# A change to a kernel

A Trainium2 kernel in Tile for eight cores. Each change is traced through the code before it is run; then its result is given, and at the end why.

## The inputs

From the reference program:

~~~python
kernel_name = 'mk_pixart_resid_d1_seqx_r8_8ba66b'
~~~

The reference program's inputs, by name, type and shape, before any split over the cores:

~~~text
x: bfloat16 [128, 64, 128]
cond_1024: bfloat16 [128, 128]
ctx_1024: bfloat16 [128, 64, 128]
L0_xcond_attn1_wq: bfloat16 [128, 1024]
L0_xcond_attn1_wk: bfloat16 [128, 1024]
L0_xcond_attn1_wv: bfloat16 [128, 1024]
L0_xcond_attn1_wo: bfloat16 [1024, 128]
L0_xcond_attn1_bo: bfloat16 [128]
L0_xcond_attn2_wq: bfloat16 [128, 1024]
L0_xcond_attn2_wk: bfloat16 [128, 1024]
L0_xcond_attn2_wv: bfloat16 [128, 1024]
L0_xcond_attn2_wo: bfloat16 [1024, 128]
L0_xcond_attn2_bo: bfloat16 [128]
L0_xcond_ff_w1: bfloat16 [128, 1024]
L0_xcond_ff_b1: bfloat16 [1024]
L0_xcond_ff_w2: bfloat16 [512, 128]
L0_xcond_ff_b2: bfloat16 [128]
L0_xcond_norm1_w: bfloat16 [128, 256]
L0_xcond_norm1_b: bfloat16 [256]
L0_xcond_norm2_w: bfloat16 [128, 256]
L0_xcond_norm2_b: bfloat16 [256]
L0_xcond_norm3_w: bfloat16 [128, 256]
L0_xcond_norm3_b: bfloat16 [256]
L0_ffn_wqkv: bfloat16 [24, 128]
L0_ffn_w1: bfloat16 [8, 704, 128]
L0_ffn_w2: bfloat16 [8, 128, 352]
~~~

## The kernel

This version passes the check below.

~~~python
import numpy as np
import concourse.bass as bass
import concourse.tile as tile
from concourse import mybir
from concourse.kernels.custom_comms import mesh
dt = mybir.dt
A = mybir.AluOpType
AF = mybir.ActivationFunctionType
AX = mybir.AxisListType
F32, F32R, F16, BF16, U32 = dt.float32, dt.float32r, dt.float16, dt.bfloat16, dt.uint32
NG, NE, NF = 4, 8, 352
EPS = 1e-5
WARM = 7
START, START1, START2, START3, MSTART = 3, 6, 10, 8, 16
ZMIN, ZMAX = 1e-20, 1e30
FO = (0, 128, 224)
def input_shard_spec():
    s = (("core_a", "core_b", "hbm"), None, None)
    return {"x": s, "ctx_1024": s, "cond_1024": s[:2]}
def kernel(tc, ins, outs):
    nc = tc.nc
    out = outs[0]
    W = {k[len("L0_xcond_"):]: v for k, v in ins.items() if k.startswith("L0_xcond_")}
    x, cond, ctx = ins["x"], ins["cond_1024"], ins["ctx_1024"]
    xf = x[:, :, :].rearrange("b s d -> (b s) d")
    cf = ctx[:, :, :].rearrange("b s d -> (b s) d")
    import contextlib
    st = contextlib.ExitStack()
    with st:
        cp = st.enter_context(tc.tile_pool(name="const", bufs=1))
        gp = st.enter_context(tc.tile_pool(name="grp", bufs=2))
        sp = st.enter_context(tc.tile_pool(name="small", bufs=3))
        pp = st.enter_context(tc.tile_pool(name="ps", bufs=8, space=bass.MemoryType.PSUM))
        BANKS = {'ye': 1, 'ps': 7}
        KIND = {"s": "moe", "ag": "moe", "z": "ye", "ye": "ye", "bad": "ye", "nT": "side", "m": "side", "sb": "side"}
        def psum(name="ps"):
            k = KIND.get(name, "ps")
            k = k if k in BANKS else "ps"
            return pp.tile([128, 512], F32, name=name, tag=k, bufs=BANKS[k])
        def const(shape, dtype, name):
            return cp.tile(shape, dtype, name=name)
        x0 = const([128, 8, 128], BF16, "x0")
        xr = xf.rearrange("(t p) d -> p t d", p=128)
        nc.sync.dma_start(out=x0[:, :2], in_=xr[:, :2])
        condT = const([128, 16], BF16, "condT")
        nc.scalar.dma_start_transpose(out=condT[:], in_=cond[:, :])
        def wload(name, eng, shape=None, ap=None):
            t = const(shape or [128, 1024], BF16, name)
            eng.dma_start(out=t[:], in_=ap if ap is not None else W[name][:, :])
            return t
        nw, nb, wts, rows = {}, {}, {}, {}
        def load_norm(i, eng):
            nw[i] = wload(f"norm{i}_w", eng, [128, 256])
            nb[i] = wload(f"norm{i}_b", eng, [128, 2], W[f"norm{i}_b"][:].rearrange("(h p) -> p h", p=128))
        def load_row(nm, eng):
            rows[nm] = const([128, 128], BF16, "r" + nm)
            eng.dma_start(out=rows[nm][:], in_=W[nm][:].partition_broadcast(128))
        nw[1] = wload("norm1_w", nc.sync, [128, 256])
        nb[1] = wload("norm1_b", nc.scalar, [128, 2], W["norm1_b"][:].rearrange("(h p) -> p h", p=128))
        wvr = gp.tile([128, 2, 1024], BF16, name="wvr", tag="P")
        def load_attn(i, what):
            for c in what:
                if c == "v":
                    nc.sync.dma_start(out=wvr[:, i - 1], in_=W[f"attn{i}_wv"][:, :])
                elif c == "o":
                    wts["o", i] = wload(f"attn{i}_wo", nc.sync, [128, 8, 128], W[f"attn{i}_wo"][:, :].rearrange("(hp p) d -> p hp d", p=128))
                else:
                    wts[c, i] = wload(f"attn{i}_w{c}", nc.sync)
        load_attn(1, "k")
        load_attn(1, "q")
        load_attn(1, "v")
        nc.scalar.dma_start(out=x0[:, 2:], in_=xr[:, 2:])
        ctxT = const([128, 1024], BF16, "ctxT")
        KB = [const([128, 2, 8, 2, 64, 4], BF16, "KB0")]
        VB = [const([128, 2, 2, 4, 2, 64, 4], BF16, "VB0")]
        K2B = [KB[0][:, i].bitcast(F16) for i in range(2)]
        V2B = [VB[0][:, i].bitcast(F16) for i in range(2)]
        flat = lambda t: t[:].rearrange("p a b c k d -> p (a b c k d)").bitcast(F32)
        flat7 = lambda t: t[:].rearrange("p a b c d k e -> p (a b c d k e)").bitcast(F32)
        mhalf = const([128, 4], F32, "mhalf")
        nc.gpsimd.memset(mhalf[:], -0.5)
        io = sp.tile([128, 128], dt.int32, name="io", tag="ic", bufs=2)
        nc.gpsimd.iota(io[:], pattern=[[1, 128]], base=0, channel_multiplier=-1)
        ip = const([128, 1], dt.int32, "ip")
        nc.gpsimd.iota(ip[:], pattern=[[0, 1]], base=0, channel_multiplier=1)
        ic = sp.tile([128, 128], dt.int32, name="ic", tag="ic", bufs=2)
        nc.gpsimd.iota(ic[:], pattern=[[1, 128]], base=0, channel_multiplier=0)
        nc.vector.memset(flat(KB[0])[:, :2048], 0.0)
        ident = const([128, 128], F32, "ident")
        nc.vector.tensor_scalar(ident[:], io[:], 0, None, A.is_equal)
        nc.gpsimd.memset(flat(KB[0])[:, 2048:], 0.0)
        for i in range(WARM):
            wps = psum("warm")
            nc.tensor.matmul(wps[:], lhsT=KB[0][:, 0, 0].rearrange("p a k b -> p (a k b)")[:, :128],
                             rhs=KB[0][:, 0, 0].rearrange("p a k b -> p (a k b)"), start=True, stop=True)
        emb = {}
        def make_emb(i):
            if i > 1:
                yield
            ps = psum()
            for h in range(2):
                nc.tensor.matmul(ps[:, h * 16:h * 16 + 16], lhsT=nw[i][:, h * 128:h * 128 + 128], rhs=condT[:], start=True, stop=True)
            e = const([128, 2, 16], F32, f"emb{i}")
            b1 = const([128, 2], F32, f"embb{i}")
            nc.gpsimd.tensor_copy(b1[:], nb[i][:])
            nc.gpsimd.tensor_scalar(b1[:, 0:1], b1[:, 0:1], 1.0, None, A.add)
            for h in range(2):
                nc.vector.tensor_scalar(e[:, h, :], ps[:, h * 16:h * 16 + 16], b1[:, h:h + 1], None, A.add)
            emb[i] = e
            yield
        xl = const([128, 8, 128], F32, "xl")
        def ln_stats(src, n=2):
            mv = sp.tile([128, n, 2], F32, name="mv", tag=f"mv{n}", bufs=6 if n == 2 else 2)
            for i in range(n):
                s6 = sp.tile([128, 6], F32, name="s6", tag="s6")
                nc.vector.bn_stats(s6[:], src(i))
                nc.vector.bn_aggr(mv[:, i, :], s6[:])
            return mv
        def power(mv, mul, add, name):
            n = mv.shape[1]
            ve = sp.tile([128, n], F32, name="ve", tag=f"ve{n}", bufs=3 if n == 2 else 1)
            nc.gpsimd.tensor_scalar(ve[:], mv[:, :, 1], mul, add, A.mult, A.add)
            rs = sp.tile([128, n], F32, name=name, tag=f"{name}{n}", bufs=3 if n == 2 else 1)
            nc.gpsimd.tensor_tensor(rs[:], ve[:], mhalf[:, :n], A.pow)
            return rs
        def normed(i, src, mv, rs, name):
            n = sp.tile([128, 128], F32, name=name, tag="nrm", bufs=4)
            nc.vector.tensor_scalar(n[:], src, mv[:, i, 0:1], rs[:, i:i + 1], A.subtract, A.mult)
            return n
        def transpose2(tiles):
            ps = psum("nT")
            for i, n in enumerate(tiles):
                nc.tensor.transpose(ps[:, i * 128:(i + 1) * 128], n[:], ident[:])
            return ps
        def adaln(g, which, ps):
            e = emb[which]
            sc = e[:, 0, g * 4:g * 4 + 4]
            sh = e[:, 1, g * 4:g * 4 + 4]
            v = lambda ap: ap.rearrange("p (b q) -> p b q", b=4)
            t1 = sp.tile([128, 256], F32, name="t1", tag="t1", bufs=2)
            nc.vector.tensor_tensor(v(t1[:]), v(ps[:, :256]), sc[:, :, None].to_broadcast([128, 4, 64]), A.mult)
            t2 = sp.tile([128, 256], F32, name="t2", tag="t2", bufs=2)
            nc.gpsimd.tensor_tensor(v(t2[:]), v(t1[:]), sh[:, :, None].to_broadcast([128, 4, 64]), A.add)
            hT = gp.tile([128, 2, 256], BF16, name="hT", tag="hT", bufs=4)
            st8["hT", which, g] = hT
            yield
            nc.scalar.copy(hT[:, 0, :], t2[:])
            nc.gpsimd.tensor_tensor(hT[:, 1, :], t2[:], hT[:, 0, :], A.subtract)
        def split(dst_hi, dst_lo, ps):
            nc.scalar.copy(dst_hi, ps)
            nc.vector.tensor_tensor(dst_lo, ps, dst_hi, A.subtract)
        def two(ap):
            return ap.rearrange("p (c q) -> p c q", c=2)
        wvp = {}
        def permute_wv(i, eng):
            wvp[i] = const([128, 2, 2, 64, 4], BF16, f"wvp{i}")
            wr = wvr[:, i - 1].rearrange("d (b a h x) -> d h b x a", b=2, a=4, h=2)
            for h2 in range(2):
                for hb in range(2):
                    eng.tensor_copy(wvp[i][:, h2, hb], wr[:, h2, hb])
        def wv_half(i, h2):
            return wvp[i][:, h2].rearrange("d b x a -> d (b x a)")
        def kperm(ap):
            return ap.rearrange("p c k b -> p c b k")
        def stat(ap):
            return ap.rearrange("p s k -> p (s k)")
        def residual_bias(g, row, extra=None):
            r = sp.tile([128, 2, 128], F32, name="resb", tag="resb", bufs=3)
            for i in range(2):
                t = g * 2 + i
                nc.gpsimd.tensor_tensor(r[:, i, :], xl[:, t, :], rows[row][:], A.add)
                if extra is not None:
                    nc.gpsimd.tensor_tensor(r[:, i, :], r[:, i, :], extra[:, t, :], A.add)
            return r
        st8 = {}
        late = []
        def flush():
            while late:
                late.pop()()
        def ln1(g):
            t0 = g * 2
            mv = ln_stats(lambda i: x0[:, t0 + i, :])
            r2 = power(mv, 1.0 + EPS, EPS * EPS, "r2")
            yield
            ns = [normed(i, x0[:, t0 + i, :], mv, r2, "n1") for i in range(2)]
            yield
            yield from adaln(g, 1, transpose2(ns))
            st8["mv", g] = mv
        def ln1b(g):
            t0 = g * 2
            mv = st8["mv", g]
            rs = power(mv, 1.0, EPS, "rs")
            yield
            for i in range(2):
                nc.gpsimd.tensor_scalar(xl[:, t0 + i, :], x0[:, t0 + i, :], mv[:, i, 0:1], rs[:, i:i + 1], A.subtract, A.mult)
            st8["res", 1, g] = residual_bias(g, "attn1_bo")
        def lnx(which, row, extra=None):
            def f(g):
                t0 = g * 2
                mv = ln_stats(lambda i: xl[:, t0 + i, :])
                rs = power(mv, 1.0, EPS, "rs")
                yield
                ns = [normed(i, xl[:, t0 + i, :], mv, rs, "n2") for i in range(2)]
                yield
                yield from adaln(g, which, transpose2(ns))
                yield
                st8["res", which, g] = residual_bias(g, row, extra)
            return f
        def kq(which, g):
            one = which == 1
            dt_ = BF16 if one else F16
            n = 2 if one else 1
            Q = gp.tile([128, n, 8, 256], dt_, name="Q", tag="Q")
            Ks = gp.tile([128, n, 8, 64, 4], dt_, name="Ks", tag="Ks", bufs=1)
            kb, vb = (KB[0], VB[0]) if one else (K2B[g % 2], V2B[g % 2])
            st8["qkv", which, g] = (Q, kb, vb)
            for dst, w in ((Ks, wts["k", which]), (Q, wts["q", which])):
                if dst is Q or one:
                    hT = st8["hT", which, g]
                    rhs = [hT[:, 0, :], hT[:, 1, :]]
                else:
                    rhs = [ctxT[:, g * 256:g * 256 + 256]]
                for c in range(4):
                    ps = psum("qk")
                    for k in range(2):
                        hp = 2 * c + k
                        for r, x_ in enumerate(rhs):
                            nc.tensor.matmul(ps[:, k * 256:(k + 1) * 256], lhsT=w[:, hp * 128:(hp + 1) * 128], rhs=x_,
                                             start=(r == 0), stop=(r == len(rhs) - 1))
                    parts = [dst[:, hl, 2 * c:2 * c + 2] for hl in range(n)]
                    src = two(ps[:])
                    if dst is Ks:
                        parts = [kperm(p) for p in parts]
                        src = ps[:].rearrange("p (c b k) -> p c b k", c=2, b=4)
                    if one:
                        split(*parts, src)
                    else:
                        nc.scalar.copy(parts[0], src)
                    if dst is Ks and c == 3:
                        for hl in range(n):
                            for h2 in range(2):
                                pr = slice(h2 * 64, h2 * 64 + 64)
                                nc.sync.dma_start(out=kb[pr, hl, :, h2] if one else kb[pr, :, h2], in_=Ks[pr, hl])
                    yield
        def vv(which, g):
            one = which == 1
            n = 2 if one else 1
            Vs = gp.tile([128, n, 2, 2, 2, 256], BF16 if one else F16, name="Vs", tag="Vs", bufs=1)
            vb = st8["qkv", which, g][2]
            for h2 in range(2):
                for i in range(2):
                    ps = psum("v")
                    for hl in range(n):
                        l = st8["hT", 1, g][:, hl, i * 128:(i + 1) * 128] if one else ctxT[:, g * 256 + i * 128:g * 256 + i * 128 + 128]
                        nc.tensor.matmul(ps[:], lhsT=l, rhs=wv_half(which, h2), start=(hl == 0), stop=(hl == n - 1))
                    if one:
                        split(Vs[:, 0, h2, i], Vs[:, 1, h2, i], two(ps[:]))
                    else:
                        nc.scalar.copy(Vs[:, 0, h2, i], two(ps[:]))
                    yield
            def place():
                for j in range(2):
                    for h2 in range(2):
                        for hl in range(n):
                            dst = vb[h2 * 64:h2 * 64 + 64, hl, j, :, h2] if one else vb[h2 * 64:h2 * 64 + 64, j, :, h2]
                            nc.sync.dma_start(out=dst.rearrange("p c x a -> p c (x a)"),
                                              in_=Vs[j * 64:j * 64 + 64, hl, h2].rearrange("p i c x -> p (i c) x"))
            late.append(place)
        fin = const([128, 1032], BF16, "fin")
        fo = lambda t: slice(t * 128 + (8 if t > 1 else 0), t * 128 + (136 if t > 1 else 128))
        onesb = const([128, 1], BF16, "onesb")
        nc.gpsimd.memset(onesb[:], 1.0)
        def score(which, g, j):
            Q, kb, vb = st8["qkv", which, g]
            s = psum("s")
            b = slice(j * 64, j * 64 + 64)
            for hp in range(8):
                o = s[:, hp * 64:(hp + 1) * 64]
                if which == 1:
                    for n, (a, c) in enumerate(((0, 0), (0, 1), (1, 0))):
                        nc.tensor.matmul(o, lhsT=stat(kb[:, a, hp, :, :, j]), rhs=Q[:, c, hp, b], start=(n == 0), stop=(n == 2))
                else:
                    nc.tensor.matmul(o, lhsT=stat(kb[:, hp, :, :, j]), rhs=Q[:, 0, hp, b], start=True, stop=True)
            return s
        def pv(which, g, j, P):
            Q, kb, vb = st8["qkv", which, g]
            o = psum("o")
            for hp in range(8):
                rhs = P[:, j, hp * 64:(hp + 1) * 64]
                dst = o[:, hp * 64:(hp + 1) * 64]
                if which == 1:
                    for hl in range(2):
                        nc.tensor.matmul(dst, lhsT=stat(vb[:, hl, j % 2, j // 2 * 2 + hp // 4, :, :, hp % 4]), rhs=rhs, start=(hl == 0), stop=(hl == 1))
                else:
                    nc.tensor.matmul(dst, lhsT=stat(vb[:, j % 2, j // 2 * 2 + hp // 4, :, :, hp % 4]), rhs=rhs, start=True, stop=True)
            return o
        zr = const([128, 8, 32], F32, "zr")
        st8["exact"] = False
        def subtract_max(s, d):
            nc.vector.tensor_copy(d, s[:])
            mb = psum("mb")
            for c in range(4):
                cs = slice(c * 128, c * 128 + 128)
                tp = psum("tp")
                nc.tensor.transpose(tp[:, :128], d[:, cs], ident[:])
                m2 = sp.tile([128, 2], F32, name="m2", tag="ve2")
                nc.vector.tensor_reduce(m2[:], tp[:, :128].rearrange("p (s k) -> p s k", s=2), AX.X, A.max)
                mw = sp.tile([128, 128], F32, name="mw", tag="nrm", bufs=4)
                nc.vector.tensor_copy(mw[:].rearrange("p (s k) -> p s k", s=2), m2[:, :, None].to_broadcast([128, 2, 64]))
                nc.tensor.matmul(mb[:, cs], lhsT=mw[:], rhs=ident[:], start=True, stop=True)
            nc.vector.tensor_tensor(d, d, mb[:], A.subtract)
            return d
        def check_sums():
            z = zr[:].rearrange("p i c -> p (i c)")
            lim = sp.tile([128, 2], F32, name="lim", tag="lim", bufs=1)
            nc.vector.tensor_reduce(lim[:, 0:1], z, AX.X, A.max)
            nc.vector.tensor_reduce(lim[:, 1:2], z, AX.X, A.min)
            ok = sp.tile([128, 2], F32, name="ok", tag="ok", bufs=1)
            nc.gpsimd.tensor_scalar(ok[:, 0:1], lim[:, 0:1], ZMAX, None, A.is_le)
            nc.gpsimd.tensor_scalar(ok[:, 1:2], lim[:, 1:2], ZMIN, None, A.is_ge)
            nc.gpsimd.tensor_tensor(ok[:, 0:1], ok[:, 0:1], ok[:, 1:2], A.mult)
            nc.gpsimd.tensor_scalar(fin[:, 256:264], ok[:, 0:1].to_broadcast([128, 8]), -1.0, 1.0, A.mult, A.add)
        def any_bad():
            ps = psum("bad")
            nc.tensor.matmul(ps[:1, :64], lhsT=onesb[:], rhs=allf[0][:, :, 256:264], start=True, stop=True)
            s_ = sp.tile([1, 1], F32, name="bs", tag="bs", bufs=1)
            nc.vector.tensor_reduce(s_[:], ps[:1, :64], AX.X, A.add)
            bi = sp.tile([1, 1], dt.int32, name="bi", tag="bi", bufs=1)
            nc.vector.tensor_scalar(bi[:], s_[:], 0.0, None, A.is_gt)
            return bi
        def scores(which, g, idx):
            e = gp.tile([128, 4, 512], F32R, name="e", tag="e")
            st8["e", which, g] = e
            exact = st8["exact"]
            zps = psum("z")
            def zmm(j):
                nc.tensor.matmul(zps[:], lhsT=selz[:, j, :], rhs=e[:, j, :], start=(j == 0), stop=(j == 3))
            for j in range(4):
                s = score(which, g, j)
                src = subtract_max(s, e[:, j, :].bitcast(F32)) if exact else s[:]
                nc.scalar.activation(e[:, j, :], src, AF.Exp, scale=0.125)
                if j:
                    zmm(j - 1)
                yield
            zmm(3)
            zs = sp.tile([8, 512], F32, name="zs", tag="zs", bufs=1)
            nc.scalar.copy(zs[:], zps[:8, :])
            nc.sync.dma_start(out=zr[:, idx, :], in_=zs[:].rearrange("r (c x) -> r c x", c=16))
            yield
        def values(which, g, idx):
            e = st8["e", which, g]
            zf = sp.tile([128, 32], F32, name="zf", tag="zf", bufs=2)
            zi = sp.tile([128, 2, 32], F32R, name="zi", tag="zi", bufs=2)
            nc.vector.reciprocal(zf[:], zr[:, idx, :])
            nc.vector.tensor_copy(zi[:, 0], zf[:])
            nc.vector.tensor_tensor(zi[:, 1], zf[:], zi[:, 0].bitcast(F32), A.subtract)
            r = rz[idx % 2]
            for h in range(2):
                nc.sync.dma_start(out=r[h * 8:h * 8 + 8, :].bitcast(F32).rearrange("r (c x) -> r c x", c=16), in_=zi[:, h].bitcast(F32))
            yield
            P = gp.tile([128, 4, 512], F16, name="P", tag="P")
            OT = gp.tile([128, 2, 8, 256], BF16, name="OT", tag="OT")
            def norm(j):
                rb = psum("rb")
                nc.tensor.matmul(rb[:], lhsT=selb[:, j, :], rhs=r[:], start=True, stop=True)
                nc.vector.tensor_tensor(P[:, j, :], e[:, j, :].bitcast(F32), rb[:], A.mult)
            def value(j):
                o = pv(which, g, j, P)
                ov = o[:].rearrange("p (h q) -> p h q", h=8)
                split(OT[:, 0, :, j * 64:j * 64 + 64], OT[:, 1, :, j * 64:j * 64 + 64], ov)
            def proj(i):
                ps = psum("y")
                w = wts["o", which]
                for hp in range(8):
                    for hl in range(2):
                        nc.tensor.matmul(ps[:, :128], lhsT=OT[:, hl, hp, i * 128:(i + 1) * 128], rhs=w[:, hp, :],
                                         start=(hp == 0 and hl == 0), stop=(hp == 7 and hl == 1))
                nc.vector.tensor_tensor(xl[:, g * 2 + i, :], ps[:, :128], st8["res", which, g][:, i, :], A.add)
            norm(0)
            norm(1)
            yield
            value(0)
            norm(2)
            yield
            value(1)
            norm(3)
            yield
            value(2)
            proj(0)
            yield
            value(3)
            yield
            proj(1)
        def ffn(g):
            t0 = g * 2
            hT, res = st8["hT", 3, g], st8["res", 3, g]
            Fh = gp.tile([128, 2, 4, 256], BF16, name="Fh", tag="P")
            ups, gls, fs = {}, {}, {}
            for s_ in range(6):
                c = s_
                if c < 4:
                    ps = ups[c] = psum("u")
                    for k in (1, 0):
                        for hl in range(2):
                            nc.tensor.matmul(ps[:, k * 256:(k + 1) * 256], lhsT=wts["ff1"][:, (k * 4 + c) * 128:(k * 4 + c + 1) * 128], rhs=hT[:, hl, :],
                                             start=(hl == 0), stop=(hl == 1))
                    gls[c] = sp.tile([128, 256], F32, name="gl", tag="gl", bufs=4)
                    nc.scalar.activation(gls[c][:], ps[:, 256:], AF.Gelu, bias=wts["fb"][:, 4 + c:5 + c])
                c = s_ - 2
                if 0 <= c < 4:
                    nc.scalar.copy(Fh[:, 0, c, :], fs[c][:])
                    (nc.gpsimd if c % 2 else nc.vector).tensor_tensor(Fh[:, 1, c, :], fs[c][:], Fh[:, 0, c, :], A.subtract)
                c = s_ - 1
                if 0 <= c < 4:
                    fs[c] = sp.tile([128, 256], F32, name="f32", tag="f32", bufs=4)
                    nc.vector.scalar_tensor_tensor(fs[c][:], ups[c][:, :256], wts["fb"][:, c:c + 1], gls[c][:], A.add, A.mult)
                yield
            for i in range(2):
                ps = psum("y")
                for c in range(4):
                    for hl in range(2):
                        nc.tensor.matmul(ps[:, :128], lhsT=Fh[:, hl, c, i * 128:(i + 1) * 128], rhs=wts["ff2"][:, c, :],
                                         start=(c == 0 and hl == 0), stop=(c == 3 and hl == 1))
                nc.vector.tensor_tensor(xl[:, t0 + i, :], ps[:, :128], res[:, i, :], A.add)
                yield
        hN = const([128, 2, 1024], BF16, "hN")
        sw = const([128, 8, 8], F16, "sw")
        def gate(h):
            t0, n = h * 4, 4
            mv = ln_stats(lambda i: xl[:, t0 + i, :], n)
            rs = power(mv, 1.0, EPS, "rs")
            yield
            ns = [normed(i, xl[:, t0 + i, :], mv, rs, "n4") for i in range(n)]
            yield
            gs = slice(h * 512, h * 512 + 512)
            ps = transpose2(ns)
            split(hN[:, 0, gs], hN[:, 1, gs], ps[:])
            yield
            mp = psum("m")
            for i in range(n):
                for hl in range(2):
                    nc.tensor.matmul(mp[:, i * 32:i * 32 + 32], lhsT=hN[:, hl, (t0 + i) * 128:(t0 + i) * 128 + 128], rhs=wts["wg"][:],
                                     start=(hl == 0), stop=(hl == 1))
            m = sp.tile([128, n, 32], F32, name="m", tag="m", bufs=1)
            nc.vector.tensor_copy(m[:], mp[:, :n * 32].rearrange("p (i c) -> p i c", i=n))
            yield
            B4 = [128, n, 8, 8]
            t4 = lambda nm: sp.tile(B4, F32, name=nm, tag="g" + nm, bufs=1)
            t3 = lambda nm, k, d=F32: sp.tile([128, n, k], d, name=nm, tag="g" + nm, bufs=1)
            pr, tn, dn = t4("pr"), t4("tn"), t4("dn")
            q, k_ = m[:, :, 0:8][:, :, :, None].to_broadcast(B4), m[:, :, 8:16][:, :, None, :].to_broadcast(B4)
            nc.gpsimd.tensor_tensor(pr[:], q, k_, A.mult)
            mx = t3("mx", 8)
            nc.vector.tensor_reduce(mx[:], pr[:], AX.X, A.max)
            yield
            nc.gpsimd.tensor_tensor(pr[:], pr[:], mx[:, :, :, None].to_broadcast(B4), A.subtract)
            nc.scalar.activation(tn[:], pr[:], AF.Tanh, scale=0.5)
            yield
            nc.gpsimd.tensor_scalar(dn[:], tn[:], -1.0, 1.0, A.mult, A.add)
            nc.vector.reciprocal(dn[:], dn[:])
            nc.vector.scalar_tensor_tensor(tn[:], tn[:], 1.0, dn[:], A.add, A.mult)
            yield
            nc.gpsimd.tensor_tensor(dn[:], tn[:], m[:, :, 24:32][:, :, None, :].to_broadcast(B4), A.mult)
            zz = t3("zz", 16)
            nc.vector.tensor_reduce(zz[:, :, :8], tn[:], AX.X, A.add)
            nc.vector.reciprocal(zz[:, :, :8], zz[:, :, :8])
            yield
            nc.vector.tensor_reduce(zz[:, :, 8:], dn[:], AX.X, A.add)
            lg = t3("lg", 8)
            nc.vector.tensor_tensor(lg[:], zz[:, :, :8], zz[:, :, 8:], A.mult)
            m8, i8 = t3("m8", 8), t3("i8", 8, U32)
            for i in range(n):
                nc.vector.max(m8[:, i], lg[:, i])
            for i in range(n):
                nc.vector.max_index(i8[:, i], m8[:, i], lg[:, i])
            yield
            i8f, sc = t3("i8f", 2), t3("sc", 2)
            nc.gpsimd.tensor_tensor(sc[:, :, 0], m8[:, :, 0], m8[:, :, 1], A.subtract)
            nc.scalar.activation(sc[:, :, 1], sc[:, :, 0], AF.Tanh, scale=0.5)
            nc.gpsimd.tensor_copy(i8f[:], i8[:, :, :2])
            s1 = sp.tile([128, n, 2, 8], F32, name="s1", tag="s1", bufs=1)
            nc.vector.tensor_tensor(s1[:], icf[:, None, None, :8].to_broadcast([128, n, 2, 8]), i8f[:, :, :, None].to_broadcast([128, n, 2, 8]), A.is_equal)
            yield
            nc.gpsimd.tensor_scalar(sc[:, :, 0], sc[:, :, 1], 0.5, 0.5, A.mult, A.add)
            nc.gpsimd.tensor_scalar(sc[:, :, 1], sc[:, :, 1], -0.5, 0.5, A.mult, A.add)
            nc.gpsimd.tensor_tensor(s1[:], s1[:], sc[:, :, :, None].to_broadcast([128, n, 2, 8]), A.mult)
            nc.gpsimd.tensor_tensor(sw[:, t0:t0 + n, :], s1[:, :, 0, :], s1[:, :, 1, :], A.add)
            yield
        def scaled(g):
            t0 = g * 2
            gs = slice(g * 256, g * 256 + 256)
            hs = gp.tile([128, 8, 256], BF16, name="hs", tag=("Q", "Q", "OT", "OT")[g])
            for e in range(0, NE, 2):
                ps = psum("sb")
                for k in range(2):
                    for i in range(2):
                        nc.tensor.matmul(ps[:, k * 256 + i * 128:k * 256 + i * 128 + 128],
                                         lhsT=sw[:, t0 + i, e + k:e + k + 1].to_broadcast([128, 128]), rhs=identb[:], start=True, stop=True)
                sb = sp.tile([128, 512], F16, name="sb", tag="sb", bufs=2)
                nc.scalar.copy(sb[:], ps[:])
                nc.vector.tensor_tensor(hs[:, e:e + 2, :], two(sb[:]), hN[:, 0, gs][:, None, :].to_broadcast([128, 2, 256]), A.mult)
                yield
            st8["hs", g] = hs
        def moe(g):
            gs = slice(g * 256, g * 256 + 256)
            py = psum("ye")
            def down(e, Hs):
                for i in range(2):
                    for c in range(3):
                        nc.tensor.matmul(py[:, i * 128:(i + 1) * 128], lhsT=Hs[:, c, i * 128:(i + 1) * 128],
                                         rhs=wts["w2"][:, c, e * 128:(e + 1) * 128],
                                         start=(e == 0 and i == 0 and c == 0), stop=(e == NE - 1 and i == 1 and c == 2))
            queue = []
            for e in range(NE):
                Hs = gp.tile([128, 3, 256], BF16, name="Hs", tag="Hs", bufs=3)
                for c in range(3):
                    ps = psum("ag")
                    for half, x_ in ((0, hN[:, 0, gs]), (1, st8["hs", g][:, e, :])):
                        o = e * 704 + half * 352 + FO[c]
                        nc.tensor.matmul(ps[:, half * 256:(half + 1) * 256], lhsT=wts["w1"][:, o:o + 128], rhs=x_, start=True, stop=True)
                    sa = sp.tile([128, 256], BF16, name="sa", tag="sa")
                    nc.scalar.activation(sa[:], ps[:, :256], AF.Silu)
                    nc.vector.tensor_tensor(Hs[:, c, :], ps[:, 256:], sa[:], A.mult)
                while queue:
                    down(*queue.pop(0))
                queue.append((e, Hs))
                yield
            down(*queue.pop(0))
            for i in range(2):
                t = g * 2 + i
                nc.vector.tensor_tensor(fin[:, fo(t)], py[:, i * 128:(i + 1) * 128], xl[:, t, :], A.add)
            yield
        of = out[:, :, :].rearrange("b s d -> (b s) d").rearrange("(r t p) d -> p r t d", r=8, t=8, p=128)
        kf = KB[0][:].rearrange("p a b c k d -> p (a b c k d)")
        vf = VB[0][:].rearrange("p a b c d k e -> p (a b c d k e)")
        allf = {g: (vf if g else kf)[:, o:o + 8 * n].rearrange("p (r f) -> p r f", r=8)
                for g, o, n in ((0, 0, 264), (1, 0, 256), (2, 2048, 256), (3, 4096, 256))}
        def send(g):
            a = allf[g]
            mesh.tile_mesh_allgather_device(tc, a, fin[:, g * 256 + 8 * (g > 0):g * 256 + 264], "R p f -> S p R f",
                                            replica_groups=[list(range(8))])
            for i in range(2):
                eng = nc.sync if i else nc.scalar
                eng.dma_start(out=of[:, :, 2 * g + i], in_=a[:, :, i * 128:(i + 1) * 128])
        def run(gen, n=10 ** 6):
            for _ in range(n):
                if next(gen, "end") == "end":
                    return
        def sel(part, icf=None):
            if part == 0:
                ipf = const([128, 1], F32, "ipf")
                nc.vector.tensor_copy(ipf[:], ip[:])
                icf = const([128, 128], F32, "icf")
                nc.vector.tensor_copy(icf[:], ic[:])
                ph = const([128, 1], F32, "ph")
                nc.vector.tensor_scalar(ph[:], ipf[:], 64.0, None, A.is_ge)
                for j in range(4):
                    pj = const([128, 1], F32, f"pj{j}")
                    nc.vector.tensor_scalar(pj[:], ph[:], float(2 * j), None, A.add)
                    nc.vector.tensor_scalar(selz[:, j, :], icf[:], pj[:, 0:1], None, A.is_equal)
                st8["ipf"] = ipf
                return icf
            i7 = sp.tile([128, 1], dt.int32, name="i7", tag="i7", bufs=1)
            nc.vector.tensor_scalar(i7[:], ip[:], 7, None, A.bitwise_and)
            ip7 = st8["ip7"] = const([128, 1], F32, "ip7")
            nc.vector.tensor_copy(ip7[:], i7[:])
            ch = sp.tile([128, 128], F32, name="ch", tag="ch", bufs=1)
            nc.gpsimd.tensor_scalar(ch[:], icf[:], 64.0, None, A.is_ge)
            for j in range(4):
                cj = sp.tile([128, 128], F32, name=f"cj{j}", tag="cj", bufs=1)
                nc.gpsimd.tensor_scalar(cj[:], ch[:], float(2 * j), None, A.add)
                nc.gpsimd.tensor_scalar(selb[:, j, :], cj[:], st8["ip7"][:, 0:1], None, A.is_equal)
            for i in range(2):
                t = const([128, 512], F32R, f"rz{i}")
                nc.gpsimd.tensor_scalar(t[:].rearrange("p (a b) -> p a b", a=4), icf[:, None, :].to_broadcast([128, 4, 128]), 0.0, None, A.mult)
                rz.append(t)
        selz = const([128, 4, 128], F32R, "selz")
        selb = const([128, 4, 128], F32R, "selb")
        identb = const([128, 128], F16, "identb")
        rz = []
        man = contextlib.ExitStack()
        man.enter_context(tc.manual_schedule())
        l0, l1 = ln1(0), ln1(1)
        vbz = flat7(VB[0])
        zero_vb = lambda q: nc.gpsimd.memset(vbz[:, q * 1024:(q + 1) * 1024], 0.0)
        run(l0, 1)
        run(make_emb(1))
        zero_vb(0)
        run(l0, 2)
        run(l1, 1)
        icf = sel(0)
        run(l0)
        k0 = kq(1, 0)
        run(k0, 1)
        run(l1, 1)
        run(k0, 1)
        permute_wv(1, nc.gpsimd)
        run(k0, 2)
        run(l1, 1)
        load_row("attn1_bo", nc.sync)
        load_attn(1, "o")
        run(k0, 1)
        run(l1)
        run(k0)
        for q in range(1, 4):
            zero_vb(q)
        sel(1, icf)
        nc.gpsimd.tensor_copy(identb[:], ident[:])
        def loads(i):
            if i == 0:
                nc.sync.dma_start_transpose(out=ctxT[:], in_=cf)
                load_norm(2, nc.sync)
                load_row("attn2_bo", nc.sync)
                for c in "kvqo":
                    load_attn(2, c)
            elif i == 1:
                load_norm(3, nc.sync)
                load_row("ff_b2", nc.sync)
                wts["ff1"] = wload("ff_w1", nc.sync)
                ffb1 = wload("ff_b1", nc.sync, [128, 8], W["ff_b1"][:].rearrange("(c p) -> p c", p=128))
                wts["ff2"] = wload("ff_w2", nc.sync, [128, 4, 128], W["ff_w2"][:, :].rearrange("(c p) d -> p c d", p=128))
                wts["fbr"] = ffb1
            elif i == 2:
                wg = wts["wg"] = const([128, 32], BF16, "wg")
                for r in (0, 8):
                    nc.sync.dma_start_transpose(out=wg[:, 2 * r:2 * r + 16], in_=ins["L0_ffn_wqkv"][r:r + 16, :])
                wts["w1"] = const([128, NE * 704], BF16, "w1T")
                wts["w2"] = const([128, 3, NE * 128], BF16, "w2T")
            w1f = ins["L0_ffn_w1"][:, :, :].rearrange("e f d -> (e f) d")
            w2f = ins["L0_ffn_w2"][:, :, :].rearrange("e d f -> (e d) f")
            if i in (2, 3, 4, 5):
                q = i - 2
                nc.sync.dma_start_transpose(out=wts["w1"][:, q * 1408:(q + 1) * 1408], in_=w1f[q * 1408:(q + 1) * 1408, :])
            if i in (3, 4, 5):
                c = i - 3
                nc.sync.dma_start_transpose(out=wts["w2"][:, c, :], in_=w2f[:, FO[c]:FO[c] + 128])
            if i == 6:
                nc.gpsimd.memset(wts["w2"][:32, 2, :], 0.0)
        jobs = [(1, g) for g in range(4)] + [(2, g) for g in range(4)]
        lns = [ln1] * 4 + [lnx(2, "attn2_bo")] * 4 + [lnx(3, "ff_b2", x0)] * 4
        nil = lambda: iter(())
        old = nil()
        for i in range(8):
            S = scores(*jobs[i], i)
            V = vv(*jobs[i])
            K = kq(*jobs[i + 1]) if i < 7 else nil()
            L = lns[i + 2]((i + 2) % 4)
            if i == 1:
                run(make_emb(2))
                permute_wv(2, nc.gpsimd)
            if i == 2:
                run(make_emb(3))
                wts["fb"] = const([128, 8], F32, "fb")
                nc.gpsimd.tensor_copy(wts["fb"][:], wts["fbr"][:])
            run(S, 1)
            run(L, 1)
            run(K, 1)
            run(S, 1)
            run(K, 1)
            run(S, 1)
            run(L, 1)
            run(K, 1)
            run(S, 2)
            run(K, 1)
            loads(i)
            if i == 7:
                break
            run(old, 1)
            run(V, 1)
            run(L, 1)
            for _ in range(4):
                run(old, 1)
                run(K, 1)
                run(V, 1)
                run(L, 1)
            if i < 4:
                run(ln1b(i))
            new = values(*jobs[i], i)
            run(new, 1)
            run(old)
            run(K)
            run(V)
            run(L)
            flush()
            old = new
        new = values(*jobs[7], 7)
        run(new, 1)
        man.close()
        def chain(*gens):
            for it in gens:
                yield from it
        def fast(it):
            while next(it, "end") != "end":
                next(it, "end")
                yield
        def pad(n):
            for _ in range(n):
                yield
        gens = [old, V, L, fast(ffn(0)), chain(pad(START), new), chain(pad(START), fast(ffn(1))), chain(pad(START1), lns[10](2), fast(ffn(2))),
                chain(pad(START2), lns[11](3), fast(ffn(3)), gate(1)), chain(pad(START3), gate(0), scaled(0))]
        mo, mg, aux = None, 0, None
        tick = 0
        bi = None
        while gens or mg < 4:
            for it in list(gens):
                if next(it, "end") == "end":
                    gens.remove(it)
                    if it is V:
                        flush()
            if tick == 12:
                check_sums()
            if tick >= MSTART and mo is None and ("hs", mg) in st8:
                mo = moe(mg)
                if mg < 3:
                    gens.append(chain(*[pad(1)] * (2 if mg != 1 else 0), scaled(mg + 1)))
            if mo is not None and next(mo, "end") == "end":
                send(mg)
                if mg == 0:
                    bi = any_bad()
                mo, mg = None, mg + 1
            tick += 1
        flag = nc.values_load(bi[:1, :1], min_val=0, max_val=1)
        with tc.If(flag > 0):
            st8.clear()
            st8["exact"] = True
            nc.gpsimd.memset(flat(KB[0]), 0.0)
            nc.gpsimd.memset(flat7(VB[0]), 0.0)
            for i, (which, g) in enumerate(jobs):
                run(lns[i](g))
                if which == 1:
                    run(ln1b(g))
                run(kq(which, g))
                run(scores(which, g, i))
                run(vv(which, g))
                flush()
                run(values(which, g, i))
            for g in range(4):
                run(lns[8 + g](g))
                run(ffn(g))
                if g % 2:
                    run(gate(g // 2))
            for g in range(4):
                run(scaled(g))
                run(moe(g))
                send(g)
~~~

## The check

Each version is built for the chip and then run in the instruction-level simulator with its race detector on. The run must end, and the outputs must be finite and agree with the reference within bounds. A version can fail by a data race, a semaphore race, a deadlock, NaN or inf, wrong values, a read of memory that it has not written, or a refusal by the build. The simulator fills memory that was never written with NaN and refuses most reads of bytes that still belong to an earlier tile. Tile gives a tile its slot at its first write; tiles of one tag take their slots in the order in which the code first writes them, while other ready work may be reordered; a deadlock over slots is found when the kernel is built.

## Change 1, to the kernel above

~~~diff
--- before.py
+++ after.py
@@ -639,7 +639,7 @@
         jobs = [(1, g) for g in range(4)] + [(2, g) for g in range(4)]
         lns = [ln1] * 4 + [lnx(2, "attn2_bo")] * 4 + [lnx(3, "ff_b2", x0)] * 4
         nil = lambda: iter(())
-        old = nil()
+        old = last = nil()
         for i in range(8):
             S = scores(*jobs[i], i)
             V = vv(*jobs[i])
@@ -653,9 +653,10 @@
                 wts["fb"] = const([128, 8], F32, "fb")
                 nc.gpsimd.tensor_copy(wts["fb"][:], wts["fbr"][:])
             run(S, 1)
-            run(L, 1)
             run(K, 1)
             run(S, 1)
+            run(last)
+            run(L, 1)
             run(K, 1)
             run(S, 1)
             run(L, 1)
@@ -677,12 +678,11 @@
                 run(ln1b(i))
             new = values(*jobs[i], i)
             run(new, 1)
-            run(old)
             run(K)
             run(V)
             run(L)
             flush()
-            old = new
+            old, last = new, old
         new = values(*jobs[7], 7)
         run(new, 1)
         man.close()
~~~

### Trace

1. Hunks, in order.
 - `old = last = nil()`: one exhausted iterator under two names; no buffer.
 - Loop head: L's first step (x0 or `xl`, tags `mv2`, `s6`, `ve2`, `rs2`/`r22`) moves after one K step and a second S step. `run(last)` goes just before it.
 - Loop tail: `run(old)` is removed and `old, last = new, old` added. This touches the end of `values`: `OT`, a "y" bank of tag `ps`, tag `resb`, `xl`.

2. What is left in a generator at the tail? `values` yields six times: after the rz DMAs, norm(0)/norm(1), value(0), value(1), value(2)+proj(0), and value(3). `run(new, 1)` takes one; the next trip takes 1+4=5. So exactly `proj(1)` remains, and `run(last)` executes only that.

3. Trips.
 - i=0: both nil; ends with old=v0, last=nil.
 - i=1: last is nil; v0 advances to value(3); last=v0, old=v1.
 - i=2: `run(last)` issues job 0's proj(1).
 - i=4: it issues job 2's.
 - i=7: it issues job 5's, before `break`. old=v6 goes to `gens` complete, and `new` is v7. No projection is lost.

4. Does any reader see `xl` too early? L at trip i is `lns[i+2]`. At i=2, `lnx(2)` with g=0 reads `xl` tiles 0,1. Tile 0 was written by proj(0) in trip 1, tile 1 by `run(last)` immediately before `run(L, 1)`. At i=6, lns[8](0) needs job 4, and last=v4. At i=7, lns[9](1) needs job 5, and last=v5. `ln1b(i)` writes tiles 2i,2i+1, while the deferred write is to tile 2(i-2)+1. Closed by `run(last)` preceding `run(L, 1)`.

5. Does K need the L step that was delayed? K at trip i is job i+1, whose hT (for which=1) came from L at trip i-1 or the prologue. Attention 2's Q uses hT of (2,g), made at trip g+2 and read by K at trip g+3. Independent of L's first step in this trip.

6. `OT`, bufs=2. OT of job i-1 is first written in trip i's value(0) and now freed at the head of trip i+1, before that trip's value(0) writes the next one. At most two are live. After trip 7's head, job 5's is free, leaving two for jobs 6 and 7 as before. P's last reader, value(3), has not moved.

7. `resb`, bufs=3, is the tight one. lnx's residual is its fifth step, in the second pass of the four-pass loop; ln1b's comes after that loop. First writes: res1_0 (trip 0), res1_1 (1), res2_0 then res1_2 (2), res2_1 then res1_3 (3), res2_2 (4), res2_3 (5), res3_0 (6).
 - Trip 2: res1_2 needs res1_0's slot, freed at that trip's head.
 - Trip 3: res2_1 takes res1_1's slot, freed at the head.
 - res1_3 meets res2_0, res1_2 and res2_1 all live. It waits for job 2's proj(1), now at the head of trip 4. Does this close a cycle?

8. The blocked instruction is a `nc.gpsimd.tensor_tensor`; the releasing one is VectorE's add in proj(1). Between them VectorE has values(3)'s reciprocal and copies (their zr DMA is fed by ACT and PE) and remaining K/V splits. Trip 4's head has only scores (PE, ACT) and kq for attention 2 (PE, `nc.scalar.copy`). None needs a later GpSimd result; L's `power` comes after `run(last)`. The add reads res1_2, already written. The earlier order also had this wait on a later proj(1), so it is lengthened, not new in kind.

9. The later waits: res2_2 (trip 4) on job 3's proj(1) at trip 5's head; res2_3 (trip 5) on job 4's at trip 6's head; res3_0 (trip 6) on job 5's at trip 7's head. Each stretch has no GpSimd work that VectorE needs: `make_emb` calls, which would couple them, occur only at i=1 and i=2, before any blocked residual. The w2 memset at i=6 precedes res3_0. No cycle.

10. PSUM: the "y" tile takes one of seven `ps` banks and is evacuated within proj(1). The surrounding s and qk tiles are evacuated by ACT in their own step; "z" has its own `ye` bank. No bank waits on a later step.

11. Small tags: within the moved span nothing else allocates `mv2`, `ve2` or `rs2`, so their order is unchanged. Operands and engines are unchanged. The exact branch runs each generator to its end and uses neither name.

12. The riskiest new access is the late read of `st8["res", which, g]` with three `resb` slots; it closes because `run(last)` precedes `run(L, 1)` and its VectorE predecessors need no blocked GpSimd result. The `xl` order holds too. Forecast: the version passes.

Verdict before the run: it passes the check (chance of passing: 88 in 100).

### Result

The version passed the check.

## Why change 1 passed

A near version deadlocked:

~~~text
concourse.bass_interp.DeadlockException: Deadlock detected!
Tile resb_2325 (needed by I-2326, InstTensorTensor from kernel.py::171) is waiting for a slot of tag 'resb' (without tag= or offset=, a tile's tag is its name) of pool 'small' (bufs=3); all of that tag's slots are held by resb_1624, resb_1912, resb_2169.
If the tiles on a line above must be live at the same time, raise bufs= for their tag or give some of them another tag.
Core 0, ins I-2327, InstTensorTensor from kernel.py::173 deadlocked waiting for instruction I-2326, InstTensorTensor from kernel.py::171 to complete in instruction I-2327
[cut]
~~~

From that version to this one (the hunks that bear on the fault; 8 others are left out):

~~~diff
--- before.py
+++ after.py
@@ -678,12 +670,7 @@
             run(V, 1)
             run(L, 1)
-            if i == 6:
-                run(L)
-                F = ffn(0)
             for _ in range(4):
-                run(F, 1)
                 run(old, 1)
                 run(K, 1)
-                run(F, 1)
                 run(V, 1)
                 run(L, 1)
@@ -692,10 +679,9 @@
             new = values(*jobs[i], i)
             run(new, 1)
-            run(old)
             run(K)
             run(V)
             run(L)
             flush()
-            old = new
+            old, last = new, old
         new = values(*jobs[7], 7)
         run(new, 1)
~~~

The tight place is the tag `resb`, with three slots. In trip 6, `res3_0` needs the slot of job 5's residual while those of jobs 5, 6 and 7 are held. Its Pool add therefore waits for the VectorE add in job 5's `proj(1)`, now issued by `run(last)` in trip 7. Before that add, VectorE has only work that needs no later Pool result, so it arrives.

The near version put `run(L)` and `F = ffn(0)` ahead of trip 6's four passes. The seventh F step, in pass 4, holds `nc.vector.tensor_tensor(xl[:, t0 + i, :], ps[:, :128], res[:, i, :], A.add)`, which reads the residual that cannot get a slot. Job 5's `proj(1)` came later, at the tail's `run(old)`. VectorE waits for Pool and Pool for VectorE.

The message gives the tag and three holders. Its second instruction is the `extra` add, which only `lnx(3, "ff_b2", x0)` has. The tile is likely `res3_0`: the gap from 2169 to 2325 is 156, against 257 and 288 before it, so less than a full trip. The rule comes from the code's order inside `manual_schedule` and from the message.

On a chip. No chip run of this version is shown, and a pass in the simulator leaves that open.

The trace in hindsight. The forecast was right; steps 7 to 9 decided it, and their slot order recounts correctly. Step 3 is false in "old=v6 goes to `gens` complete": trip 6's `run(new, 1)` had already taken v6's first step, leaving five yields and `proj(1)`. No projection is lost. Step 8 lists "remaining K/V splits" that do not exist: by the end of trip 3's four passes K has taken its eight steps and V its five, so the tail issues no split. Step 10 is false in saying that ACT evacuates the qk tiles: for attention 1, as in trip 2's head, `split` also has VectorE read the bank. Both slips are harmless: the splits named in step 8 do not exist, and those of trip 2's head are finished in their own step.

The residual count stops at `res3_0`. `res3_1` is made after `man.close()`, behind the residuals of jobs 6 and 7 and `res3_0`, and `ffn(0)` queues a Pool subtract and a VectorE add in code order before job 6's `proj(1)`. Ready work may be reordered there, which likely protects it; the trace does not examine it. The pass settles this build and the simulator run only.

To carry over. When a release or a consumer moves inside a manually ordered region, list for each full tag the instruction that frees the slot, and check that neither it nor anything ahead of it on its engine reads the tile still waiting for that slot or needs, directly or through another engine's queue, work queued behind the blocked write.
